# A change to a kernel

A Trainium2 kernel in raw Bass. Each change is traced through the code before it is run; then its result is given, and at the end why.

## The inputs

From the reference program:

~~~python
kernel_name = 'mk_seq_preln_d1_jaxref_r4_9e9750'
~~~

The reference program's inputs, by name, type and shape:

~~~text
L0_attn_X: float32 [2, 2048, 256]
L0_attn_Wq: float32 [256, 256]
L0_attn_Wv: float32 [256, 256]
L0_attn_q_norm_w: float32 [16, 16]
L0_attn_v_norm_w: float32 [16, 16]
L0_ffn_Wg: float32 [256, 32]
L0_ffn_W1: float32 [32, 256, 128]
L0_ffn_W2: float32 [32, 128, 256]
L0_ffn_W3: float32 [32, 256, 128]
L0_ffn_Ws1: float32 [256, 256]
L0_ffn_Ws2: float32 [256, 256]
L0_ffn_Ws3: float32 [256, 256]
~~~

## The kernel

This version passes the check below. Parts that the changes do not touch are left out, as marked.

~~~python
from contextlib import ExitStack
import concourse.bass as bass
from concourse import mybir
F32 = mybir.dt.float32
BF16 = mybir.dt.bfloat16
I32 = mybir.dt.int32
U32 = mybir.dt.uint32
ALU = mybir.AluOpType
ACT = mybir.ActivationFunctionType
AX_X = mybir.AxisListType.X
P = 128
LN_EPS = 1e-5
RMS_EPS = 1e-8
TOP_K = 4
# ... lines 15 to 20 left out
def pipelined(eng, n, unroll, lead, depth, step, before_loop=None):
    def peeled(i):
        def tile_of(skew):
            return Tile(i - skew, (i - skew) % 4, i // unroll) if 0 <= i - skew < n else None
        step(tile_of)
    def looped(r, k):
        def tile_of(skew):
            return Tile(r * unroll + (k - skew), (k - skew) % unroll if unroll == 4 else (k - skew) % 2, r)
        step(tile_of)
    assert lead % unroll == 0 and n % unroll == 0
    for i in range(lead):
        peeled(i)
    if before_loop is not None:
        before_loop()
    with eng.Fori(lead // unroll, n // unroll) as r:
        for k in range(unroll):
            looped(r, k)
    for i in range(n, n + depth):
        peeled(i)
def wait(eng, sem, count, most=None):
    if isinstance(count, int):
        if count <= 0:
            return
        if most is not None:
            count = min(count, most)
    eng.wait_ge(sem, count)
def wait_at_ends(eng, sem, count, most=None):
    if isinstance(count, int):
        wait(eng, sem, count, most)
def build(nc, X, Wq, Wv, q_norm_w, v_norm_w, Wg, W1, W2, W3, Ws1, Ws2, Ws3, out):
    B, L, D = X.shape
    H, d = q_norm_w.shape
    E = Wg.shape[1]
    F = W1.shape[2]
    FS = Ws1.shape[1]
    T = B * L
    NT = T // P
    NTB = L // P
    KC = D // P
# ... lines 60 to 64 left out
    NJ = PAIRS // P + E
# ... lines 66 to 71 left out
    with ctx:
# ... lines 73 to 90 left out
        ident = sb("ident", [P, P])
        tri = sb("tri", [P, P])
        keep = sb("keep", [P, NT + 2])
        wqc = sb("wqc", [P, KC])
        wvc = sb("wvc", [P, KC])
        wg = sb("wg", [P, KC, E])
# ... lines 97 to 99 left out
        head_mask = sb("head_mask", [P, KC, P])
        tri_bf = sb("tri_bf", [P, P], BF16)
        ones_bf = sb("ones_bf", [P, P], BF16)
        eidx_i = sb("eidx_i", [P, NJ // 4], I32)
        eidx = sb("eidx", [P, NJ // 4])
        ebase = sb("ebase", [P, E])
        pair_i = sb("pair_i", [P, NT * TOP_K], I32)
        pair_all = sb("pair_all", [P, NT, TOP_K])
        st = sb("st", [P, 6])
        mv1 = sb("mv1", [P, 2, 2])
        rs1 = sb("rs1", [P, 2])
        st2 = sb("st2", [P, 6])
        mv2 = sb("mv2", [P, 2, 2])
        rs2 = sb("rs2", [P, 2])
        ss = sb("ss", [P, 2, 2 * H])
# ... lines 115 to 125 left out
        w_raw = sb("w_raw", [P, KC * P])
        w_bd = sb("w_bd", [P, 2, KC * P])
        lg = sb("lg", [P, 2, E])
        m8 = sb("m8", [P, 8])
        nmx = sb("nmx", [P, 2])
        ex = sb("ex", [P, 2, E])
        se = sb("se", [P, 2])
        rin = sb("rin", [P, 1])
        prob = sb("prob", [P, E])
        t8 = sb("t8", [P, 8])
        ix = sb("ix", [P, 8], U32)
        ixf = sb("ixf", [P, TOP_K])
        oh = sb("oh", [P, TOP_K, E])
        ohr = sb("ohr", [P, TOP_K, E])
        mask = sb("mask", [P, 2, E], BF16)
        mcum = sb("mcum", [P, 2, E], BF16)
        rk = sb("rk", [P, E])
        place = sb("place", [P, E])
        pos = sb("pos", [P, TOP_K])
        posi = sb("posi", [P, 2, TOP_K], I32)
        pid = sb("pid", [P, 2, TOP_K])
        posi_all = sb("posi_all", [P, NT, TOP_K], I32)
        wts = sb("wts", [P, NT, TOP_K])
# ... lines 149 to 155 left out
        sq = part(512)
        qm = part(512).rearrange("p (r g l) -> p r g l", r=2, g=2)
        qn = part(512).rearrange("p (b c) -> p b c", b=2)
        qT = part(256).rearrange("p (g l) -> p g l", g=2)
        vp = part(2 * NP_ * 3 * d).rearrange("p (b n k e) -> p b n k e", b=2, n=NP_, k=3)
        xn = part(512).rearrange("p (b c) -> p b c", b=2)
        xnT = part(512).rearrange("p (b g m) -> p b g m", b=2, g=2)
        oT = part(512).rearrange("p (b g l) -> p b g l", b=2, g=2)
        xn2 = part(512).rearrange("p (b c) -> p b c", b=2)
        x2T = part(512).rearrange("p (b g l) -> p b g l", b=2, g=2)
        wqv = part(KC * 512).rearrange("p (k c) -> p k c", k=KC)
# ... lines 167 to 209 left out
        pT0, pT1, pQV, pO = pb("pT0"), pb("pT1"), pb("pQV"), pb("pO")
        pS = [pb(f"pS{j}") for j in range(4)]
# ... lines 212 to 220 left out
        S = {n: sem(n) for n in names}
        stored = [sem(f"stored{b}") for b in range(2)]
        scattered = [sem(f"scattered{b}") for b in range(2)]
# ... lines 224 to 228 left out
        lead_a = 8
        POOL_CONSTS = 27
        def settled(eng, sem, count):
            wait(eng, sem, count)
            if not isinstance(count, int):
                eng.sem_inc(passed[eng.engine], 1)
        block = ctx.enter_context(nc.Block())
        @block.sync
        def _(sp):
            sp.dma_start(xall[:, 0:lead_a, :], x_tiles[:, 0:lead_a, :]).then_inc(S["x_first"], 16)
# ... lines 239 to 244 left out
            sp.dma_start(wg[:], Wg.rearrange("(k p) e -> p k e", p=P)).then_inc(S["wg_in"], 16)
            sp.dma_start(xall[:, lead_a:NT, :], x_tiles[:, lead_a:NT, :]).then_inc(S["x_rest"], 16)
# ... lines 247 to 255 left out
            def step(tile_of):
                if (a := tile_of(3)) is not None:
                    wait(sp, S["xn2_done"], a.t + 1)
                    sp.dma_start(xn2_rows.rearrange("(t p) c -> t p c", p=P)[bass.ds(a.t, 1)].rearrange("a p c -> (a p) c"),
                                 xn2[:, a.b, :]).then_inc(stored[a.b], 16)
            pipelined(sp, NT, 2, lead_a, 5, step)
            sp.wait_ge(S["o_ps"], NT)
            sp.wait_ge(S["ot_ps"], NT)
            sp.wait_ge(S["logits_ps"], NT)
            for b in range(2):
                sp.wait_ge(stored[b], 16 * NT // 2)
# ... lines 267 to 273 left out
            def out_step(tile_of):
                if (a := tile_of(0)) is not None:
                    wait(sp, S["summed"], a.t + 1)
                    sp.dma_start(out_tiles[bass.ds(a.t, 1)].rearrange("a p c -> (a p) c"),
                                 xall[:, bass.ds(a.t, 1), :].rearrange("p a c -> p (a c)")).then_inc(final[a.b], 16)
            pipelined(sp, NT, 2, 2, 0, out_step)
            for b in range(2):
                sp.wait_ge(final[b], 16 * NT // 2)
        @block.gpsimd
        def _(pool):
            def pool_wait(sem, count, most=None):
                settled(pool, sem, count)
            pool.memset(pad, float(PAIRS)).then_inc(S["consts_pool"], 1)
# ... lines 287 to 316 left out
            chain(pool.memset(w_bd[:], 0.0))
            chain(pool.memset(vp, 0.0))
            chain(pool.memset(mcum[:], 0.0))
# ... lines 320 to 323 left out
            pool.wait_ge(S["lists_padded"], 16)
            def scatter(a, k):
                pool.indirect_dma_start(out=lists, out_offset=bass.IndirectOffsetOnAxis(ap=posi[:, a.b, k:k + 1], axis=0),
                                        in_=pid[:, a.b, k:k + 1], in_offset=None).then_inc(scattered[a.b], 16)
            def step(tile_of):
                if (a := tile_of(0)) is not None:
                    pool_wait(S["mean1"], a.t + 1)
                    pool_wait(S["xn_done"], a.t - 1)
                    pool.tensor_scalar(var1[:], mv1[:, a.b, 1:2], LN_EPS, None, ALU.add).then_inc(S["var1_done"], 1)
# ... lines 333 to 339 stand in the diff
                    pool_wait(S["pid_done"], a.t + 1)
# ... lines 341 to 357 stand in the diff
                    pool.tensor_tensor(gg[:], guess[:], guess[:], ALU.mult).then_inc(S["gg_done"], 1)
                    pool_wait(S["msq_done"], a.t + 1)
                    pool_wait(S["gg_done"], a.t + 1)
                    pool.tensor_tensor(mgg[:], msq[:], gg[:], ALU.mult).then_inc(S["mgg_done"], 1)
                    pool_wait(S["mgg_done"], a.t + 1)
# ... lines 363 to 375 stand in the diff
            for n, rows_n in enumerate((P, NJ - P)):
                pool.indirect_dma_start(out=lj[0:rows_n, n, :], out_offset=None, in_=lists_blocks,
                                        in_offset=bass.IndirectOffsetOnAxis(ap=blk_i[0:rows_n, n:n + 1], axis=0)
                                        ).then_inc(S["tab_lj_in"], 16)
            pool.wait_ge(S["tab_done"], 1)
            def expert_step(tile_of):
                if (a := tile_of(1)) is not None:
                    pool_wait(S["xT_ps"], a.t - 3)
                    pool_wait(S["bcopy"], a.t + 1)
                    pool.indirect_dma_start(out=xg[:, a.ring, :], out_offset=None, in_=xn2_rows,
                                            in_offset=bass.IndirectOffsetOnAxis(ap=tok_b[:, a.ring:a.ring + 1], axis=0)
                                            ).then_inc(gathered[a.ring], 16)
            pipelined(pool, NJ, 4, 8, 8, expert_step)
# ... lines 389 to 391 left out
            def rows_step(tile_of):
                if (a := tile_of(0)) is not None:
                    pool_wait(S["summed"], a.t - 3)
                    pool_wait(S["rcopy"], a.t + 1)
                    for k in range(TOP_K):
                        pool.indirect_dma_start(out=rows[:, a.ring, k, :], out_offset=None, in_=y_rows,
                                                in_offset=bass.IndirectOffsetOnAxis(ap=row_b[:, a.ring, k:k + 1], axis=0)
                                                ).then_inc(rows_in[a.ring], 16)
            pipelined(pool, NT, 4, 4, 0, rows_step)
        @block.scalar
        def _(act):
            for k in range(KC):
# ... lines 404 to 426 stand in the diff
                        for g in range(KC):
# ... lines 428 to 470 stand in the diff
                    wait(act, S["xT_ps"], a.t + 1)
                    wait(act, S["hb_ps"], a.t - 1)
                    act.copy(xgT[:, a.b], pT0[:, 0:D].rearrange("p (g m) -> p g m", g=KC)).then_inc(S["xT_done"], 1)
                if (a := tile_of(5)) is not None:
                    wait(act, S["hb_ps"], a.t + 1)
                    wait(act, S["ge_done"], a.t - 1)
                    act.activation(sge[:, a.b, :], pS[a.b][:, 0:F], ACT.Silu).then_inc(S["sge_done"], 1)
                if (a := tile_of(6)) is not None:
                    wait(act, S["y_ps"], a.t + 1)
                    wait(act, put[a.ring], (a.t - a.ring) * 4)
                    act.copy(y[:, a.ring, :], pS[2 + a.b][:, 0:D]).then_inc(S["y_done"], 1)
            pipelined(act, NJ, 4, 8, 8, expert_step)
            for b in range(4):
                act.wait_ge(put[b], 16 * NJ // 4)
            def shared_step(tile_of):
                if (a := tile_of(0)) is not None:
                    for m in range(FC):
                        wait(act, S["h_ps"], FC * a.t + m + 1)
                        wait(act, S["gsh_done"], FC * (a.t - 1) + m + 1)
                        act.activation(sg[:, m, :], pS[2 * m][:], ACT.Silu).then_inc(S["silu_done"], 1)
            pipelined(act, NG, 2, 2, 1, shared_step)
        @block.tensor
        def _(pe):
            pe.wait_ge(S["w_in"], 32)
            pe.wait_ge(S["consts_pool"], POOL_CONSTS)
            for k in range(KC):
                for n, w in enumerate((wq_in, wv_in)):
                    for o in range(KC):
                        at = n * D + o * P
                        last = pe.transpose((pT0, pT1)[k][:, at:at + P], w[:, o, k * P:(k + 1) * P], ident[:])
                last.then_inc(S["wt_ps"], 1)
            pe.wait_ge(S["wt_done"], KC)
# ... lines 503 to 513 stand in the diff
                        pe.matmul(pO[:, g * P:(g + 1) * P], w_bd[:, a.b, g * P:(g + 1) * P], qT[:, g, :],
                                  start=(g == 0), stop=False, skip_group_check=True)
                    for g in range(KC):
                        for r in range(2):
                            for j in range(4):
                                last = pe.matmul(pO[32 * j:32 * j + 32, g * P:(g + 1) * P],
# ... lines 520 to 596 stand in the diff
            pe.wait_ge(S["tab_blk"], 1)
            for n in range(2):
                last = pe.matmul(pT1[0:1, n * P:(n + 1) * P], ejc[:, n:n + 1], ident[:], start=True, stop=True)
            last.then_inc(S["erow_ps"], 1)
            pe.wait_ge(S["tab_lj_in"], 32)
            pe.transpose(pT0[:, 0:P], lj[:, 0, :], ident[:])
            pe.transpose(pT0[:, P:NJ], lj[0:NJ - P, 1, :], ident[0:NJ - P, 0:NJ - P]).then_inc(S["tab_ps"], 1)
            pe.wait_ge(S["tab_done"], 1)
# ... lines 605 to 607 left out
            pe.wait_ge(S["masked"], 2 * NT)
            number = [pe.alloc_register(f"expert{n}") for n in range(4)]
            def load_number(a):
                pe.reg_load(number[a.ring], erow[0:1, bass.ds(a.t, 1)])
            def expert_of(a):
                return nc.s_assert_within(pe.snap(number[a.ring]), 0, E - 1, skip_runtime_bounds_check_because="the table holds experts 0 .. E-1 only")
            def expert_step(tile_of):
                if (a := tile_of(4)) is not None:
                    wait(pe, gathered[a.ring], (a.t - a.ring) * 4 + 16)
                    wait(pe, S["xT_done"], a.t)
                    for g in range(KC):
                        last = pe.transpose(pT0[:, g * P:(g + 1) * P], xg[:, a.ring, g * P:(g + 1) * P], ident[:])
                    last.then_inc(S["xT_ps"], 1)
                if (a := tile_of(6)) is not None:
                    wait(pe, S["ge_done"], a.t + 1)
                    wait(pe, S["gT_done"], a.t)
                    pe.transpose(pT1[:, 0:P], ge[:, a.b, :], ident[:]).then_inc(S["gT_ps"], 1)
                if (a := tile_of(5)) is not None:
# ... lines 626 to 628 left out
                    for k in range(KC):
                        last = pe.matmul(pS[a.b][:, 0:2 * F], xgT[:, a.b, k, :],
                                         w13[:, bass.ds(e, 1), k, :, :].rearrange("p a n f -> p (a n f)"),
                                         start=(k == 0), stop=(k == KC - 1))
                    last.then_inc(S["hb_ps"], 1)
# ... lines 634 to 645 left out
            def shared_step(tile_of):
                if (a := tile_of(0)) is not None:
                    for m in range(FC):
                        wait(pe, S["gsh_done"], FC * (a.t - 1) + m + 1)
                        for n in range(2):
                            for k in range(KC):
                                last = pe.matmul(pS[2 * m + n][:], ws13[:, k, n, m * P:(m + 1) * P],
                                                 x2T_all[:, k, bass.ds(a.t * TG, TG)], start=(k == 0), stop=(k == KC - 1))
                        last.then_inc(S["h_ps"], 1)
                if (a := tile_of(1)) is not None:
                    wait(pe, S["gsh_done"], FC * (a.t + 1))
                    for q in range(TG // P):
                        wait(pe, S["z_done"], 4 * a.t + q - 1)
                        for m in range(FC):
                            last = pe.matmul((pQV, pO)[q % 2][:, 0:D], gsh[:, a.b, m, q * P:(q + 1) * P], ws2[:, m, :],
                                             start=(m == 0), stop=(m == FC - 1))
                        last.then_inc(S["z_ps"], 1)
            pipelined(pe, NG, 2, 4, 1, shared_step)
        @block.vector
        def _(dve):
# ... lines 666 to 674 left out
            chain(dve.tensor_scalar(par_f[:, 0:1], par_f[:, 1:2], -1.0, 1.0, ALU.mult, ALU.add))
            chain(dve.tensor_copy(eidx[:], eidx_i[:]))
            chain(dve.tensor_copy(pair_all[:].rearrange("p t k -> p (t k)"), pair_i[:]))
            chain(dve.tensor_scalar(ebase[:], eidx[:, 0:E], float(T), None, ALU.mult))
            for r in range(2):
                chain(dve.tensor_scalar(mwq[:, r, :], wqc[:], par_f[:, r:r + 1], None, ALU.mult))
            for g in range(KC):
                chain(dve.tensor_scalar(head_mask[:, g, :], head_mask[:, g, :], wqc[:, g:g + 1], None, ALU.mult))
            chain(dve.tensor_copy(jc[:], jc_i[:]))
# ... lines 684 to 690 stand in the diff
                    dve.tensor_tensor(qn[:, a1.b, :].rearrange("p (h e) -> p h e", e=d), pQV[:, 0:D].rearrange("p (h e) -> p h e", e=d),
                                      rr[:, a1.b, 0:H].unsqueeze(2).to_broadcast([P, H, d]), ALU.mult).then_inc(S["qn_done"], 1)
                    wait(dve, S["o_ps"], a1.t - 1)
# ... lines 694 to 800 stand in the diff
                ins.then_inc(S["tabs"], 1)
                dve.wait_ge(S["tabs"], r[0])
            dve.wait_ge(S["cnt_ps"], 1)
            tab(dve.tensor_scalar(cnt_i[:], pT1[:, 0:E], float(P - 1), None, ALU.add))
            tab(dve.tensor_scalar(nt_i[:], cnt_i[:], 7, None, ALU.logical_shift_right))
            tab(dve.tensor_copy(ntf[:], nt_i[:]))
            tab(dve.tensor_tensor_scan(endt[:], ones_f[:], ntf[:], 0.0, ALU.mult, ALU.add))
            for n in range(2):
                tab(dve.tensor_scalar(behind[:, n, :], endt[:], jc[:, n:n + 1], None, ALU.is_le))
            tab(dve.tensor_reduce(ej[:], behind[:], AX_X, ALU.add))
            tab(dve.tensor_tensor(bnt[:], behind[:], ntf[:].unsqueeze(1).to_broadcast([P, 2, E]), ALU.mult))
            tab(dve.tensor_reduce(stj[:], bnt[:], AX_X, ALU.add))
            tab(dve.tensor_tensor(jrel[:], jc[:], stj[:], ALU.subtract))
            tab(dve.scalar_tensor_tensor(out=blk[:], in0=ej[:], scalar=float(NBE), in1=jrel[:], op0=ALU.mult, op1=ALU.add))
            tab(dve.tensor_scalar(blk_i[:], blk[:], float(NB), None, ALU.min))
            tab(dve.tensor_scalar(ejc[:], ej[:], float(E - 1), None, ALU.min))
# ... lines 817 to 830 left out
            dve.tensor_copy(erow[:], pT1[0:1, 0:256]).then_inc(S["erow_done"], 1)
# ... lines 832 to 836 left out
            def expert_step(tile_of):
                if (a := tile_of(0)) is not None and a.ring == 0:
                    wait(dve, S["row_tab"], a.turn)
                    dve.tensor_scalar(moved[:], place_ef[:], eidx[:, bass.ds(a.turn, 1)], shift[:, bass.ds(a.turn, 1)],
                                      ALU.is_equal, ALU.mult).then_inc(S["moved_done"], 1)
                if (a := tile_of(0)) is not None and a.ring == 2:
                    wait(dve, S["moved_done"], a.turn + 1)
                    dve.tensor_tensor(rowf[:], rowf[:], moved[:], ALU.add).then_inc(S["row_tab"], 1)
                if (a := tile_of(0)) is not None:
                    wait(dve, gathered[a.ring], (a.t - a.ring) * 4)
                    dve.tensor_copy(tok_b[:, a.ring:a.ring + 1], tok_i[:, bass.ds(a.t, 1)]).then_inc(S["bcopy"], 1)
                if (a := tile_of(6)) is not None:
                    wait(dve, S["gT_ps"], a.t + 1)
                    wait(dve, S["y_ps"], a.t - 1)
                    dve.tensor_copy(geT[:, a.b, :], pT1[:, 0:P]).then_inc(S["gT_done"], 1)
                if (a := tile_of(5)) is not None:
                    wait(dve, S["sge_done"], a.t + 1)
                    wait(dve, S["gT_ps"], a.t - 1)
                    dve.tensor_tensor(ge[:, a.b, :], sge[:, a.b, :], pS[a.b][:, F:2 * F], ALU.mult).then_inc(S["ge_done"], 1)
# ... lines 856 to 860 left out
            def group_step(tile_of):
                if (a := tile_of(0)) is not None:
                    for m in range(FC):
                        wait(dve, S["silu_done"], FC * a.t + m + 1)
                        wait(dve, S["z_ps"], QT_ * (a.t - 1))
                        dve.tensor_tensor(gsh[:, a.b, m, :], sg[:, m, :], pS[2 * m + 1][:], ALU.mult).then_inc(S["gsh_done"], 1)
                if (a := tile_of(1)) is not None:
                    for q in range(QT_):
# ... lines 869 to 871 left out
                        dve.tensor_tensor(xt, xt, (pQV, pO)[q % 2][:, 0:D], ALU.add).then_inc(S["z_done"], 1)
                        wait(dve, S["z_done"], t + 1)
                        wait(dve, rows_in[q], 16 * TOP_K * (a.t + 1))
                        for k in range(TOP_K):
# ... lines 876 to 878 left out
                            if k < TOP_K - 1:
                                ins.then_inc(S["added"], 1)
                                wait(dve, S["added"], (TOP_K - 1) * t + k + 1)
# ... lines 882 to 905 left out
~~~

## The check

Each version is built for the chip and then run in the instruction-level simulator with its race detector on. The run must end, and the outputs must be finite and agree with the reference within bounds. A version can fail by a data race, a semaphore race, a deadlock, NaN or inf, wrong values, a read of memory that it has not written, or a refusal by the build. The simulator fills memory that was never written with NaN and refuses most reads of bytes that still belong to an earlier tile.

## Change 1, to the kernel above

~~~diff
--- before.py
+++ after.py
@@ -333,7 +333,7 @@
                     pool_wait(S["var1_done"], a.t + 1)
                     pool.tensor_tensor(rs1[:, a.b:a.b + 1], var1[:], minus_half[:], ALU.pow
                                        ).then_inc(S["rstd1"], 1)
-                if (a := tile_of(5)) is not None:
+                if (a := tile_of(6)) is not None:
                     pool_wait(scattered[a.b], (a.t - a.b) * 32, None)
                     pool.tensor_copy(pid[:, a.b, :], pair_all[:, bass.ds(a.t, 1), :].rearrange("p a k -> p (a k)")
                                      ).then_inc(S["pid_done"], 1)
@@ -341,17 +341,14 @@
                     pool_wait(S["pos_done"], a.t + 1)
                     scatter(a, 0)
                     scatter(a, 1)
-                if (a := tile_of(3)) is not None:
+                if (a := tile_of(4)) is not None:
                     pool_wait(S["mean2"], a.t + 1)
                     pool_wait(S["xn2_done"], a.t - 1)
                     pool.tensor_scalar(var2[:], mv2[:, a.b, 1:2], LN_EPS, None, ALU.add).then_inc(S["var2_done"], 1)
                     pool_wait(S["var2_done"], a.t + 1)
                     pool.tensor_tensor(rs2[:, a.b:a.b + 1], var2[:], minus_half[:], ALU.pow
                                        ).then_inc(S["rstd2"], 1)
-                if (a := tile_of(5)) is not None:
-                    scatter(a, 2)
-                    scatter(a, 3)
-                if (a := tile_of(0)) is not None:
+                if (a := tile_of(1)) is not None:
                     pool_wait(S["guess_done"], a.t + 1)
                     pool_wait(S["v_done"], a.t - 1)
                     pool.tensor_scalar(msq[:], ss[:, a.b, :], RMS_EPS, None, ALU.add).then_inc(S["msq_done"], 1)
@@ -363,13 +360,16 @@
                     pool.tensor_scalar(fac[:], mgg[:], -0.5, 1.5, ALU.mult, ALU.add).then_inc(S["fac_done"], 1)
                     pool_wait(S["fac_done"], a.t + 1)
                     pool.tensor_tensor(rr[:, a.b, :], guess[:], fac[:], ALU.mult).then_inc(S["rms_done"], 1)
-                if (a := tile_of(1)) is not None:
+                if (a := tile_of(6)) is not None:
+                    scatter(a, 2)
+                    scatter(a, 3)
+                if (a := tile_of(2)) is not None:
                     for j in range(2):
                         pool_wait(S["s_copied"], 2 * a.t + j + 1)
                         v = s_sb[:, j].rearrange("p g r l -> p (g r) l")
                         pool.affine_select(out=v, in_=v, compare_op=ALU.is_ge, fill=0.0, base=0,
                                            pattern=[[0, 4], [1, P]], channel_multiplier=-1).then_inc(S["masked_pool"], 1)
-            pipelined(pool, NT, 2, lead_a, 5, step)
+            pipelined(pool, NT, 2, lead_a, 6, step)
             pool.wait_ge(S["tab_blk"], 1)
             for b in range(2):
                 pool.wait_ge(scattered[b], 64 * NT // 2)
@@ -404,23 +404,16 @@
                 act.wait_ge(S["wt_ps"], k + 1)
                 act.copy(wqv[:, k, :], (pT0, pT1)[k][:]).then_inc(S["wt_done"], 1)
             def step(tile_of):
-                if (a := tile_of(4)) is not None:
+                if (a := tile_of(5)) is not None:
                     wait(act, S["nmx_done"], a.t + 1)
                     wait(act, S["prob_done"], a.t - 1)
                     act.activation(ex[:, a.b, :], lg[:, a.b, :], ACT.Exp, bias=nmx[:, a.b:a.b + 1], scale=1.0,
                                    accum_out=se[:, a.b:a.b + 1]).then_inc(S["exp_done"], 1)
+                if (a := tile_of(1)) is not None:
+                    wait(act, S["qv_ps"], a.t + 1)
+                    wait(act, S["ss_done"], a.t)
+                    act.activation(sq, pQV[:], ACT.Square, scale=float(d) ** -0.5).then_inc(S["sq_done"], 1)
                 if (a := tile_of(2)) is not None:
-                    wait(act, S["o_ps"], a.t + 1)
-                    wait(act, S["ot_ps"], a.t - 1)
-                    for g in range(KC):
-                        last = act.activation(oT[:, a.b, g, :], pO[:, g * P:(g + 1) * P], ACT.Copy, scale=wvc[:, g:g + 1])
-                    last.then_inc(S["oT_done"], 1)
-                if (a := tile_of(0)) is not None:
-                    wait(act, S["xnT_ps"], a.t + 1)
-                    wait(act, S["qv_ps"], a.t - 1)
-                    wait(act, S["scores_ps"], 4 * (a.t - 1))
-                    act.copy(xnT[:, a.b], pT0[:, 0:D].rearrange("p (g m) -> p g m", g=KC)).then_inc(S["xnT_done"], 1)
-                if (a := tile_of(1)) is not None:
                     wait(act, S["qT_ps"], a.t + 1)
                     wait(act, S["scores_ps"], 4 * a.t)
                     for r in range(2):
@@ -428,43 +421,52 @@
                             last = act.activation(qm[:, r, g, :], pT1[:, g * P:(g + 1) * P], ACT.Copy,
                                                   scale=mwq[:, r, g:g + 1])
                     last.then_inc(S["qm_done"], 1)
-                    wait(act, S["o_ps"], a.t)
-                    act.copy(qT, pT1[:, 0:D].rearrange("p (g m) -> p g m", g=KC)).then_inc(S["qT_done"], 1)
-                if (a := tile_of(0)) is not None:
-                    wait(act, S["qv_ps"], a.t + 1)
-                    wait(act, S["ss_done"], a.t)
-                    act.activation(sq, pQV[:], ACT.Square, scale=float(d) ** -0.5).then_inc(S["sq_done"], 1)
+                if (a := tile_of(1)) is not None:
                     wait(act, S["ss_done"], a.t + 1)
                     act.activation(lnm[:], ss[:, a.b, :], ACT.Ln, bias=eps_col[:]).then_inc(S["ln_done"], 1)
                     wait(act, S["ln_done"], a.t + 1)
                     wait(act, S["rms_done"], a.t)
                     act.activation(guess[:], lnm[:], ACT.Exp, scale=-0.5).then_inc(S["guess_done"], 1)
                 if (a := tile_of(3)) is not None:
+                    wait(act, S["o_ps"], a.t + 1)
+                    wait(act, S["ot_ps"], a.t - 1)
+                    for g in range(KC):
+                        last = act.activation(oT[:, a.b, g, :], pO[:, g * P:(g + 1) * P], ACT.Copy, scale=wvc[:, g:g + 1])
+                    last.then_inc(S["oT_done"], 1)
+                if (a := tile_of(2)) is not None:
+                    wait(act, S["o_ps"], a.t)
+                    act.copy(qT, pT1[:, 0:D].rearrange("p (g m) -> p g m", g=KC)).then_inc(S["qT_done"], 1)
+                if (a := tile_of(4)) is not None:
                     wait(act, S["x2T_ps"], a.t + 1)
                     wait(act, S["logits_ps"], a.t - 1)
-                    src = pT0[:, 0:D].rearrange("p (g m) -> p g m", g=KC)
+                    src = pT0[:, D:2 * D].rearrange("p (g m) -> p g m", g=KC)
                     act.copy(x2T[:, a.b], src)
                     act.copy(x2T_all[:].rearrange("p k (t l) -> p k t l", l=P)[:, :, bass.ds(a.t, 1), :].rearrange("p k a l -> p k (a l)"),
                              src).then_inc(S["x2T_done"], 1)
-                if (a := tile_of(1)) is not None:
+                if (a := tile_of(2)) is not None:
                     for j in range(2):
                         wait(act, S["scores_ps"], 4 * a.t + j + 1)
                         wait(act, S["o_ps"], a.t)
                         act.copy(s_sb[:, j].rearrange("p g r l -> p (g r l)"), pS[j][:]).then_inc(S["s_copied"], 1)
-                if (a := tile_of(4)) is not None:
+                if (a := tile_of(0)) is not None:
+                    wait(act, S["xnT_ps"], a.t + 1)
+                    wait(act, S["qv_ps"], a.t - 1)
+                    wait(act, S["scores_ps"], 4 * (a.t - 1))
+                    act.copy(xnT[:, a.b], pT0[:, D:2 * D].rearrange("p (g m) -> p g m", g=KC)).then_inc(S["xnT_done"], 1)
+                if (a := tile_of(5)) is not None:
                     wait(act, S["rank_ps"], a.t + 1)
                     wait(act, S["placed_done"], a.t)
-                    act.copy(rk[:], pT1[:, 0:E]).then_inc(S["rk_done"], 1)
-                if (a := tile_of(3)) is not None:
+                    act.copy(rk[:], pT1[:, D:D + E]).then_inc(S["rk_done"], 1)
+                if (a := tile_of(4)) is not None:
                     wait(act, S["logits_ps"], a.t + 1)
                     wait(act, S["nmx_done"], a.t - 1)
                     wait(act, S["exp_done"], a.t - 1)
-                    act.copy(lg[:, a.b, :], pO[:, D:D + E]).then_inc(S["lg_done"], 1)
+                    act.copy(lg[:, a.b, :], pT1[:, D + E:D + 2 * E]).then_inc(S["lg_done"], 1)
             act.wait_ge(S["wc_in"], 64)
             act.wait_ge(S["consts_pool"], POOL_CONSTS)
             act.wait_ge(S["consts_dve"], 8)
             act.preload_act_table_set("natural_log_exp_and_others")
-            pipelined(act, NT, 2, lead_a, 5, step)
+            pipelined(act, NT, 2, lead_a, 6, step)
             act.preload_act_table(ACT.Silu)
             def expert_step(tile_of):
                 if (a := tile_of(4)) is not None:
@@ -503,11 +505,28 @@
             pe.wait_ge(S["consts_dve"], 5)
             pe.wait_ge(S["wg_in"], 16)
             def step(tile_of):
+                if (a := tile_of(1)) is not None:
+                    wait(pe, S["xnT_done"], a.t + 1)
+                    wait(pe, S["v_done"], a.t)
+                    for k in range(KC):
+                        last = pe.matmul(pQV[:], xnT[:, a.b, k, :], wqv[:, k, :], start=(k == 0), stop=(k == KC - 1))
+                    last.then_inc(S["qv_ps"], 1)
+                if (a := tile_of(4)) is not None:
+                    wait(pe, S["oT_done"], a.t + 1)
+                    wait_at_ends(pe, S["x2_done"], a.t)
+                    for g in range(KC):
+                        last = pe.transpose(pO[:, D + g * P:D + (g + 1) * P], oT[:, a.b, g, :], ident[:])
+                    last.then_inc(S["ot_ps"], 1)
                 if (a := tile_of(2)) is not None:
+                    wait(pe, S["qn_done"], a.t + 1)
+                    wait(pe, S["qT_done"], a.t)
+                    for g in range(KC):
+                        last = pe.transpose(pT1[:, g * P:(g + 1) * P], qn[:, a.b, g * P:(g + 1) * P], ident[:])
+                    last.then_inc(S["qT_ps"], 1)
+                if (a := tile_of(3)) is not None:
                     wait(pe, S["qT_done"], a.t + 1)
                     wait(pe, S["state_done"], a.t)
-                    wait(pe, S["oT_done"], a.t)
-                    wait(pe, S["lg_done"], a.t - 1)
+                    wait_at_ends(pe, S["oT_done"], a.t)
                     wait(pe, S["masked"], 2 * a.t + 2)
                     wait(pe, S["masked_pool"], 2 * a.t + 2)
                     for g in range(KC):
@@ -520,77 +539,49 @@
                                                  vp[:, a.b, 4 * g + j, r:r + 2, :], s_sb[:, j, g, r, :],
                                                  start=False, stop=(r == 1), skip_group_check=True)
                     last.then_inc(S["o_ps"], 1)
-                if (a := tile_of(3)) is not None:
-                    wait(pe, S["oT_done"], a.t + 1)
-                    wait(pe, S["rk_done"], a.t - 1)
-                    wait_at_ends(pe, S["qT_done"], a.t + 2, NT)
-                    wait_at_ends(pe, S["x2_done"], a.t)
-                    for g in range(KC):
-                        last = pe.transpose(pT1[:, g * P:(g + 1) * P], oT[:, a.b, g, :], ident[:])
-                    last.then_inc(S["ot_ps"], 1)
-                if (a := tile_of(0)) is not None:
-                    wait(pe, S["xn_done"], a.t + 1)
-                    wait(pe, S["x2T_done"], a.t - 3)
-                    wait_at_ends(pe, S["xnT_done"], a.t)
-                    wait_at_ends(pe, S["raw_done"], a.t - 1)
-                    for g in range(KC):
-                        last = pe.transpose(pT0[:, g * P:(g + 1) * P], xn[:, a.b, g * P:(g + 1) * P], ident[:])
-                    last.then_inc(S["xnT_ps"], 1)
-                if (a := tile_of(1)) is not None:
-                    wait(pe, S["qn_done"], a.t + 1)
-                    wait(pe, S["x2_done"], a.t - 1)
-                    wait_at_ends(pe, S["qT_done"], a.t)
-                    for g in range(KC):
-                        last = pe.transpose(pT1[:, g * P:(g + 1) * P], qn[:, a.b, g * P:(g + 1) * P], ident[:])
-                    last.then_inc(S["qT_ps"], 1)
+                if (a := tile_of(2)) is not None:
                     wait(pe, S["v_done"], a.t + 1)
-                    wait(pe, S["xnT_done"], a.t + 2, NT)
-                    wait_at_ends(pe, S["x2T_done"], a.t - 2)
+                    wait(pe, S["raw_done"], a.t)
                     for g in range(KC):
                         last = pe.matmul(pT0[:, g * P:(g + 1) * P], xn[:, a.b, g * P:(g + 1) * P],
                                          vp[:, a.b, 4 * g:4 * g + 4, 0:3:2, :], start=True, stop=True)
                     last.then_inc(S["state_ps"], 1)
-                if (a := tile_of(0)) is not None:
-                    wait(pe, S["xnT_done"], a.t + 1)
-                    wait(pe, S["v_done"], a.t)
-                    for k in range(KC):
-                        last = pe.matmul(pQV[:], xnT[:, a.b, k, :], wqv[:, k, :], start=(k == 0), stop=(k == KC - 1))
-                    last.then_inc(S["qv_ps"], 1)
-                if (a := tile_of(1)) is not None:
                     wait(pe, S["qm_done"], a.t + 1)
-                    wait(pe, S["masked"], 2 * a.t)
-                    wait(pe, S["s_copied"], 2 * a.t)
+                    wait_at_ends(pe, S["masked"], 2 * a.t)
+                    wait_at_ends(pe, S["s_copied"], 2 * a.t)
                 for g in range(KC):
-                    if (a := tile_of(1)) is not None:
+                    if (a := tile_of(2)) is not None:
                         for j in range(4):
                             last = pe.matmul(pS[j][:, g * 256:(g + 1) * 256], xnT[32 * j:32 * j + 32, a.b, g, :],
                                              qm[32 * j:32 * j + 32, :, g, :], start=(g == 0), stop=True,
                                              skip_group_check=True)
                             if g == KC - 1:
                                 last.then_inc(S["scores_ps"], 1)
-                    if g == 0 and (a := tile_of(3)) is not None:
+                    if g == 0 and (a := tile_of(4)) is not None:
                         wait(pe, S["xn2_done"], a.t + 1)
-                        wait(pe, S["raw_done"], a.t + 3, NT)
                         wait_at_ends(pe, S["x2T_done"], a.t)
                         for c in range(KC):
-                            last = pe.transpose(pT0[:, c * P:(c + 1) * P], xn2[:, a.b, c * P:(c + 1) * P], ident[:])
+                            last = pe.transpose(pT0[:, D + c * P:D + (c + 1) * P], xn2[:, a.b, c * P:(c + 1) * P], ident[:])
                         last.then_inc(S["x2T_ps"], 1)
-                if (a := tile_of(4)) is not None:
+                if (a := tile_of(0)) is not None:
+                    wait(pe, S["xn_done"], a.t + 1)
+                    wait(pe, S["x2T_done"], a.t - 3)
+                    for g in range(KC):
+                        last = pe.transpose(pT0[:, D + g * P:D + (g + 1) * P], xn[:, a.b, g * P:(g + 1) * P], ident[:])
+                    last.then_inc(S["xnT_ps"], 1)
+                if (a := tile_of(5)) is not None:
                     wait(pe, S["mask_done"], a.t + 1)
                     wait(pe, S["mcum_done"], a.t)
-                    wait(pe, S["qT_done"], a.t + 4, NT)
-                    wait_at_ends(pe, S["x2_done"], a.t + 2, NT)
                     wait_at_ends(pe, S["rk_done"], a.t)
-                    pe.matmul(pT1[:, 0:E], tri_bf[:], mask[:, a.b, :], start=True, stop=False)
-                    pe.matmul(pT1[:, 0:E], ones_bf[:], mcum[:, a.b, :], start=False, stop=True).then_inc(S["rank_ps"], 1)
-                if (a := tile_of(3)) is not None:
+                    pe.matmul(pT1[:, D:D + E], tri_bf[:], mask[:, a.b, :], start=True, stop=False)
+                    pe.matmul(pT1[:, D:D + E], ones_bf[:], mcum[:, a.b, :], start=False, stop=True).then_inc(S["rank_ps"], 1)
+                if (a := tile_of(4)) is not None:
                     wait(pe, S["x2T_done"], a.t + 1)
-                    wait(pe, S["oT_done"], a.t + 2, NT)
                     wait_at_ends(pe, S["lg_done"], a.t)
                     for k in range(KC):
-                        last = pe.matmul(pO[:, D:D + E], x2T[:, a.b, k, :], wg[:, k, :], start=(k == 0), stop=(k == KC - 1))
+                        last = pe.matmul(pT1[:, D + E:D + 2 * E], x2T[:, a.b, k, :], wg[:, k, :], start=(k == 0), stop=(k == KC - 1))
                     last.then_inc(S["logits_ps"], 1)
-            pipelined(pe, NT, 2, lead_a, 5, step)
+            pipelined(pe, NT, 2, lead_a, 6, step)
             pe.wait_ge(S["mcum_done"], NT)
             pe.wait_ge(S["rk_done"], NT)
             pe.matmul(pT1[:, 0:E], ones_bf[:], mcum[:, NT % 2, :], start=True, stop=True).then_inc(S["cnt_ps"], 1)
@@ -684,7 +675,100 @@
             def x_tile(a):
                 return xall[:, bass.ds(a.t, 1), :].rearrange("p a c -> p (a c)")
             def step(tile_of):
-                a0, a1, a3, a4, a5 = (tile_of(s) for s in (0, 1, 3, 4, 5))
+                a0, a1, a2, a4, a5, a6 = (tile_of(s) for s in (0, 1, 2, 4, 5, 6))
+                if a0 is not None:
+                    dve.bn_stats(st[:], x_tile(a0)).then_inc(S["stats1"], 1)
+                if a6 is not None:
+                    wait(dve, S["rk_done"], a6.t + 1)
+                    dve.tensor_tensor(place[:], rk[:], ebase[:], ALU.add).then_inc(S["placed_done"], 1)
+                if a5 is not None:
+                    settled(dve, S["lg_done"], a5.t + 1)
+                    dve.max(m8[:], lg[:, a5.b, :]).then_inc(S["max_done"], 1)
+                if a0 is not None:
+                    settled(dve, S["stats1"], a0.t + 1)
+                    dve.bn_aggr(mv1[:, a0.b, :], st[:]).then_inc(S["mean1"], 1)
+                if a6 is not None:
+                    wait(dve, S["placed_done"], a6.t + 1)
+                    dve.tensor_tensor(ohr[:], oh[:], place[:].unsqueeze(1).to_broadcast([P, TOP_K, E]), ALU.mult
+                                      ).then_inc(S["place_done"], 1)
+                if a5 is not None:
+                    wait(dve, S["max_done"], a5.t + 1)
+                    wait(dve, S["exp_done"], a5.t - 1)
+                    dve.tensor_scalar(nmx[:, a5.b:a5.b + 1], m8[:, 0:1], -1.0, None, ALU.mult).then_inc(S["nmx_done"], 1)
+                if a6 is not None:
+                    wait(dve, S["place_done"], a6.t + 1)
+                    dve.tensor_reduce(pos[:], ohr[:], AX_X, ALU.add).then_inc(S["pos_kept"], 1)
+                if a6 is not None:
+                    wait(dve, S["pos_kept"], a6.t + 1)
+                    wait(dve, scattered[a6.b], (a6.t - a6.b) * 32)
+                    dve.tensor_copy(posi[:, a6.b, :], pos[:]).then_inc(S["pos_done"], 1)
+                    dve.tensor_copy(posi_all[:, bass.ds(a6.t, 1), :].rearrange("p a k -> p (a k)"), pos[:])
+                if a5 is not None:
+                    t1 = a5.t + 1
+                    wait(dve, S["exp_done"], t1)
+                    dve.reciprocal(rin[:], se[:, a5.b:a5.b + 1]).then_inc(S["rin_done"], 1)
+                if a4 is not None:
+                    wait(dve, S["ot_ps"], a4.t + 1)
+                    dve.tensor_tensor(x_tile(a4), x_tile(a4), pO[:, D:2 * D], ALU.add).then_inc(S["x2_done"], 1)
+                if a1 is not None:
+                    wait(dve, S["sq_done"], a1.t + 1)
+                    wait(dve, S["rms_done"], a1.t - 1)
+                    dve.tensor_reduce(ss[:, a1.b, :], sq.rearrange("p (h e) -> p h e", e=d), AX_X, ALU.add
+                                      ).then_inc(S["ss_done"], 1)
+                if a5 is not None:
+                    wait(dve, S["rin_done"], t1)
+                    dve.tensor_scalar(prob[:], ex[:, a5.b, :], rin[:], None, ALU.mult).then_inc(S["prob_done"], 1)
+                if a4 is not None:
+                    settled(dve, S["x2_done"], a4.t + 1)
+                    dve.bn_stats(st2[:], x_tile(a4)).then_inc(S["stats2"], 1)
+                if a5 is not None:
+                    settled(dve, S["prob_done"], t1)
+                    dve.max(t8[:], prob[:]).then_inc(S["top_done"], 1)
+                if a4 is not None:
+                    settled(dve, S["stats2"], a4.t + 1)
+                    dve.bn_aggr(mv2[:, a4.b, :], st2[:]).then_inc(S["mean2"], 1)
+                if a5 is not None:
+                    settled(dve, S["top_done"], t1)
+                    dve.max_index(ix[:], t8[:], prob[:]).then_inc(S["ix_done"], 1)
+                    dve.tensor_copy(wts[:, bass.ds(a5.t, 1), :].rearrange("p a k -> p (a k)"), t8[:, 0:TOP_K])
+                if a5 is not None:
+                    wait(dve, S["ix_done"], t1)
+                    dve.tensor_copy(ixf[:], ix[:, 0:TOP_K]).then_inc(S["ixf_done"], 1)
+                if a2 is not None:
+                    wait(dve, S["state_ps"], a2.t + 1)
+                    dve.scalar_tensor_tensor(out=w_raw[:], in0=w_raw[:], scalar=keep[:, bass.ds(a2.t, 1)], in1=pT0[:, 0:D],
+                                             op0=ALU.mult, op1=ALU.add).then_inc(S["raw_done"], 1)
+                if a5 is not None:
+                    wait(dve, S["ixf_done"], t1)
+                    dve.tensor_tensor(oh[:], eidx[:, 0:E].unsqueeze(1).to_broadcast([P, TOP_K, E]),
+                                      ixf[:].unsqueeze(2).to_broadcast([P, TOP_K, E]), ALU.is_equal).then_inc(S["oh_done"], 1)
+                if a2 is not None:
+                    wait(dve, S["raw_done"], a2.t + 1)
+                    wait(dve, S["o_ps"], a2.t)
+                    dve.scalar_tensor_tensor(out=w_bd[:, 1 - a2.b, :], in0=w_raw[:], scalar=keep[:, bass.ds(a2.t + 1, 1)],
+                                             in1=head_mask[:].rearrange("p g c -> p (g c)"), op0=ALU.mult, op1=ALU.mult
+                                             ).then_inc(S["state_done"], 1)
+                if a5 is not None:
+                    wait(dve, S["oh_done"], t1)
+                    with nc.allow_low_precision("0 and 1 are exact"):
+                        dve.tensor_reduce(mask[:, a5.b, :], oh[:].rearrange("p k e -> p e k"), AX_X, ALU.add
+                                          ).then_inc(S["mask_done"], 1)
+                if a0 is not None:
+                    wait(dve, S["rstd1"], a0.t + 1)
+                    wait(dve, S["state_ps"], a0.t - 1)
+                    dve.tensor_scalar(xn[:, a0.b, :], x_tile(a0), mv1[:, a0.b, 0:1], rs1[:, a0.b:a0.b + 1],
+                                      ALU.subtract, ALU.mult).then_inc(S["xn_done"], 1)
+                if a4 is not None:
+                    wait(dve, S["rstd2"], a4.t + 1)
+                    wait(dve, S["x2T_ps"], a4.t - 1)
+                    wait(dve, stored[a4.b], (a4.t - a4.b) * 8)
+                    dve.tensor_scalar(xn2[:, a4.b, :], x_tile(a4), mv2[:, a4.b, 0:1], rs2[:, a4.b:a4.b + 1],
+                                      ALU.subtract, ALU.mult).then_inc(S["xn2_done"], 1)
+                if a5 is not None:
+                    wait(dve, S["mask_done"], t1)
+                    wait(dve, S["rank_ps"], a5.t)
+                    dve.tensor_tensor(mcum[:, 1 - a5.b, :], mcum[:, a5.b, :], mask[:, a5.b, :], ALU.add
+                                      ).then_inc(S["mcum_done"], 1)
                 if a1 is not None:
                     wait(dve, S["rms_done"], a1.t + 1)
                     wait(dve, S["qT_ps"], a1.t - 1)
@@ -694,107 +778,14 @@
                     dve.tensor_tensor(vp[:, a1.b, :, 0:3:2, :], pQV[:, D:2 * D].rearrange("p (n r e) -> p n r e", r=2, e=d),
                                       rr[:, a1.b, H:2 * H].rearrange("p (n r) -> p n r", r=2).unsqueeze(3).to_broadcast([P, NP_, 2, d]),
                                       ALU.mult).then_inc(S["v_done"], 1)
-                if a0 is not None:
-                    dve.bn_stats(st[:], x_tile(a0)).then_inc(S["stats1"], 1)
-                if a5 is not None:
-                    wait(dve, S["rk_done"], a5.t + 1)
-                    dve.tensor_tensor(place[:], rk[:], ebase[:], ALU.add).then_inc(S["placed_done"], 1)
-                if a4 is not None:
-                    settled(dve, S["lg_done"], a4.t + 1)
-                    dve.max(m8[:], lg[:, a4.b, :]).then_inc(S["max_done"], 1)
-                if a0 is not None:
-                    settled(dve, S["stats1"], a0.t + 1)
-                    dve.bn_aggr(mv1[:, a0.b, :], st[:]).then_inc(S["mean1"], 1)
-                if a5 is not None:
-                    wait(dve, S["placed_done"], a5.t + 1)
-                    dve.tensor_tensor(ohr[:], oh[:], place[:].unsqueeze(1).to_broadcast([P, TOP_K, E]), ALU.mult
-                                      ).then_inc(S["place_done"], 1)
-                if a4 is not None:
-                    wait(dve, S["max_done"], a4.t + 1)
-                    wait(dve, S["exp_done"], a4.t - 1)
-                    dve.tensor_scalar(nmx[:, a4.b:a4.b + 1], m8[:, 0:1], -1.0, None, ALU.mult).then_inc(S["nmx_done"], 1)
-                if a5 is not None:
-                    wait(dve, S["place_done"], a5.t + 1)
-                    dve.tensor_reduce(pos[:], ohr[:], AX_X, ALU.add).then_inc(S["pos_kept"], 1)
-                if a0 is not None:
-                    wait(dve, S["rstd1"], a0.t + 1)
-                    wait(dve, S["state_ps"], a0.t - 1)
-                    dve.tensor_scalar(xn[:, a0.b, :], x_tile(a0), mv1[:, a0.b, 0:1], rs1[:, a0.b:a0.b + 1],
-                                      ALU.subtract, ALU.mult).then_inc(S["xn_done"], 1)
-                if a5 is not None:
-                    wait(dve, S["pos_kept"], a5.t + 1)
-                    wait(dve, scattered[a5.b], (a5.t - a5.b) * 32)
-                    dve.tensor_copy(posi[:, a5.b, :], pos[:]).then_inc(S["pos_done"], 1)
-                    dve.tensor_copy(posi_all[:, bass.ds(a5.t, 1), :].rearrange("p a k -> p (a k)"), pos[:])
-                if a4 is not None:
-                    t1 = a4.t + 1
-                    wait(dve, S["exp_done"], t1)
-                    dve.reciprocal(rin[:], se[:, a4.b:a4.b + 1]).then_inc(S["rin_done"], 1)
-                if a3 is not None:
-                    wait(dve, S["ot_ps"], a3.t + 1)
-                    dve.tensor_tensor(x_tile(a3), x_tile(a3), pT1[:, 0:D], ALU.add).then_inc(S["x2_done"], 1)
-                if a4 is not None:
-                    wait(dve, S["rin_done"], t1)
-                    dve.tensor_scalar(prob[:], ex[:, a4.b, :], rin[:], None, ALU.mult).then_inc(S["prob_done"], 1)
-                if a3 is not None:
-                    settled(dve, S["x2_done"], a3.t + 1)
-                    dve.bn_stats(st2[:], x_tile(a3)).then_inc(S["stats2"], 1)
-                if a4 is not None:
-                    settled(dve, S["prob_done"], t1)
-                    dve.max(t8[:], prob[:]).then_inc(S["top_done"], 1)
-                if a3 is not None:
-                    settled(dve, S["stats2"], a3.t + 1)
-                    dve.bn_aggr(mv2[:, a3.b, :], st2[:]).then_inc(S["mean2"], 1)
-                if a4 is not None:
-                    settled(dve, S["top_done"], t1)
-                    dve.max_index(ix[:], t8[:], prob[:]).then_inc(S["ix_done"], 1)
-                    dve.tensor_copy(wts[:, bass.ds(a4.t, 1), :].rearrange("p a k -> p (a k)"), t8[:, 0:TOP_K])
-                if a1 is not None:
-                    wait(dve, S["state_ps"], a1.t + 1)
-                    dve.scalar_tensor_tensor(out=w_raw[:], in0=w_raw[:], scalar=keep[:, bass.ds(a1.t, 1)], in1=pT0[:, 0:D],
-                                             op0=ALU.mult, op1=ALU.add).then_inc(S["raw_done"], 1)
-                if a4 is not None:
-                    wait(dve, S["ix_done"], t1)
-                    dve.tensor_copy(ixf[:], ix[:, 0:TOP_K]).then_inc(S["ixf_done"], 1)
-                if a1 is not None:
-                    wait(dve, S["raw_done"], a1.t + 1)
-                    wait(dve, S["o_ps"], a1.t)
-                    dve.scalar_tensor_tensor(out=w_bd[:, 1 - a1.b, :], in0=w_raw[:], scalar=keep[:, bass.ds(a1.t + 1, 1)],
-                                             in1=head_mask[:].rearrange("p g c -> p (g c)"), op0=ALU.mult, op1=ALU.mult
-                                             ).then_inc(S["state_done"], 1)
-                if a4 is not None:
-                    wait(dve, S["ixf_done"], t1)
-                    dve.tensor_tensor(oh[:], eidx[:, 0:E].unsqueeze(1).to_broadcast([P, TOP_K, E]),
-                                      ixf[:].unsqueeze(2).to_broadcast([P, TOP_K, E]), ALU.is_equal).then_inc(S["oh_done"], 1)
-                if a3 is not None:
-                    wait(dve, S["rstd2"], a3.t + 1)
-                    wait(dve, S["x2T_ps"], a3.t - 1)
-                    wait(dve, stored[a3.b], (a3.t - a3.b) * 8)
-                    dve.tensor_scalar(xn2[:, a3.b, :], x_tile(a3), mv2[:, a3.b, 0:1], rs2[:, a3.b:a3.b + 1],
-                                      ALU.subtract, ALU.mult).then_inc(S["xn2_done"], 1)
-                if a4 is not None:
-                    wait(dve, S["oh_done"], t1)
-                    with nc.allow_low_precision("0 and 1 are exact"):
-                        dve.tensor_reduce(mask[:, a4.b, :], oh[:].rearrange("p k e -> p e k"), AX_X, ALU.add
-                                          ).then_inc(S["mask_done"], 1)
-                if a0 is not None:
-                    wait(dve, S["sq_done"], a0.t + 1)
-                    wait(dve, S["rms_done"], a0.t - 1)
-                    dve.tensor_reduce(ss[:, a0.b, :], sq.rearrange("p (h e) -> p h e", e=d), AX_X, ALU.add
-                                      ).then_inc(S["ss_done"], 1)
-                if a4 is not None:
-                    wait(dve, S["mask_done"], t1)
-                    wait(dve, S["rank_ps"], a4.t)
-                    dve.tensor_tensor(mcum[:, 1 - a4.b, :], mcum[:, a4.b, :], mask[:, a4.b, :], ALU.add
-                                      ).then_inc(S["mcum_done"], 1)
-                if a1 is not None:
+                if a2 is not None:
                     for j in (2, 3):
-                        wait(dve, S["scores_ps"], 4 * a1.t + j + 1)
-                        wait(dve, S["o_ps"], a1.t)
+                        wait(dve, S["scores_ps"], 4 * a2.t + j + 1)
+                        wait(dve, S["o_ps"], a2.t)
                         dve.tensor_tensor(s_sb[:, j].rearrange("p g r l -> p (g r) l"), pS[j][:].rearrange("p (n l) -> p n l", l=P),
                                           tri[:].unsqueeze(1).to_broadcast([P, 4, P]), ALU.mult).then_inc(S["masked"], 1)
             dve.wait_ge(S["x_first"], 16)
-            pipelined(dve, NT, 2, lead_a, 5, step, lambda: dve.wait_ge(S["x_rest"], 16))
+            pipelined(dve, NT, 2, lead_a, 6, step, lambda: dve.wait_ge(S["x_rest"], 16))
             r = [0]
             def tab(ins, done="tabs"):
                 r[0] += 1
~~~

### Trace

1. Hunks in order.
 - Pool: the skews rise by one (guess 1, rstd2 4, scatter 6, affine_select 2), scatters 2 and 3 move later, and the depth becomes 6.
 - ACT: the step is reordered. xnT and x2T are read from `pT0[:, D:2 * D]`, rk from `pT1[:, D:D + E]`, lg from `pT1[:, D + E:D + 2 * E]`.
 - PE: the step is reordered. ot moves from pT1 to `pO[:, D + g * P:...]`, logits from pO to pT1. Several waits are dropped.
 - DVE: reordered, with skews 0, 1, 2, 4, 5, 6. x2 now reads `pO[:, D:2 * D]`.

2. Sizes. `qT = part(256)` for KC=2 gives D=256. The start-up transposes reach column 511 of pT0, so D:2D fits a 2 KiB bank. `keep` has NT+2 columns, and `a2.t + 1` reaches NT at most. `looped` computes parity as `(k - skew) % 2`, which is right for skew 6. The printed lines bring no new operand kinds.

3. Is there a deadlock in a middle trip i?
 - PE begins with qv(i-1), which needs xnT_done i and v_done i-1, both from trip i-1.
 - ot(i-4), qT(i-2) and o(i-3) need results of trip i-1.
 - Scores need qm(i-2). ACT reaches it after exp(i-5), which needs nmx(i-5), early on DVE, and lg(i-5) from trip i-1.
 - DVE raw needs state_ps, issued by PE before the qm wait. xn2(i-4) needs rstd2; Pool reaches that after pos_done(i-6), which DVE gives early.
 - x2T, xnT, rank and logits follow.
 No cycle appears. The first trips drop branches and add the `wait_at_ends` waits, which concern earlier tiles, and the last trips run out at i=NT+5, which covers skew 6.

4. Are the SBUF rings safe?
 - xn(i) overwrites xn(i-2). `wait(dve, S["state_ps"], a0.t - 1)` asks for i-1, so state(i-2) is done.
 - xnT(i) waits for scores_ps 4(i-1), through tile i-2.
 - vp(i-1) waits for o_ps i-2, so o(i-3) has read its slot.
 - w_bd written by tile i-2 goes to the slot that o(i-3) reads, after `wait(dve, S["o_ps"], a2.t)`.
 - mcum waits for rank_ps i-5, so rank(i-6) has read the slot.
 - oh is rewritten for i-5 after ohr and pos_kept of i-6.
 Each is closed by its quoted wait.

5. pT0: three users share one bank, with state in 0:D and xnT and x2T in D:2D. Can x2T(i-4) be written while DVE reads state(i-2)? The explicit `raw_done` wait is gone. DVE, however, waits for raw_done i-1 before w_bd and writes xn2(i-4) after that, and PE waits for xn2_done i-3. The order is carried. xnT(i) likewise follows xn_done and `wait(pe, S["x2T_done"], a.t - 3)`. State(i-2) follows qv, which waited for xnT_done i. pT0 stays serial across its whole bank.

6. pO now holds o in 0:D and ot in D:2D, one bank and all quadrants. The sequence in trip i is:
 - `wait(pe, S["oT_done"], a.t + 1)`, then the transposes of ot(i-4) into D:2D, which raise ot_ps to i-3.
 - PE goes on to qT(i-2) in pT1, then o(i-3) into `pO[:, g * P:(g + 1) * P]`.
 - DVE, on ot_ps i-3, runs `dve.tensor_tensor(x_tile(a4), x_tile(a4), pO[:, D:2 * D], ALU.add)`.
 What holds o(i-3) back until that read is complete?

7. The waits of o(i-3), in numbers for i=10, tile 7:
 - qT_done ≥ 8: the ACT copy of tile 7, made in trip 9.
 - state_done ≥ 7: w_bd of tile 6, made on DVE in trip 8.
 - masked ≥ 16: tile 7, the end of DVE's trip 9.
 - masked_pool ≥ 16: Pool's trip 9.
 - oT_done by `wait_at_ends`, which does nothing inside the loop.
 The wait of qT(8) before it is qn_done ≥ 9, also from DVE's trip 9. The x2 read of tile 6 belongs to DVE's trip 10, and none of these waits for it. No wait reaches x2_done 7. The only x2_done wait on PE is `wait_at_ends(pe, S["x2_done"], a.t)` before ot; it concerns the previous tile and only the peeled trips.

8. Do the peeled trips close it? At i=4, ot(0) raises ot_ps to 1 and o(1) is the next pO write. Its wait_at_ends asks for oT_done 1, an ACT event. x2_done 1 is not asked for. The pair is open from the first tile.

9. Do disjoint columns excuse it? In bytes, yes: 0:D and D:2D do not meet, and clearing the written bits leaves the data. The Trainium skill's page "PSUM — Partial Sum Buffer" says otherwise for banks: a TensorE write and a VectorE read of one bank and quadrant at the same time collide even at disjoint columns, and the hardware does not arbitrate. The old code kept this rule for the same bank. It had `wait(pe, S["oT_done"], a.t + 2, NT)` before logits in D:D+E and `wait(pe, S["lg_done"], a.t - 1)` before o in 0:D, neither of which protects any byte. The change deletes both and gives ot no successor to them.

10. The overlap in time is likely as well. Between ot_ps and the first o matmul PE has only two transposes, while DVE must notice the semaphore and stream 256 fp32 columns. DVE may also reach x2 late, because `exp_done` of the current trip stands ahead of it.

11. pT1: qT in 0:D, rank and logits above it, all read by ACT. Is qT(i-2) held behind lg(i-5), the last ACT copy of trip i-1? Its waits are qn_done i-1 and qT_done i-2, and both ACT producers come before rk and lg in ACT's order. qv's xnT_done i also precedes them. That is a second same-bank pair left open. Rank against the qT copy is ordered in the loop by xnT's wait on x2T_done, since ACT copies qT before x2T. At i=NT there is no xnT, and the dropped `wait(pe, S["qT_done"], a.t + 4, NT)` leaves that pair open too.

12. The remaining banks. pQV is rewritten only after v_done, and Square comes before that through ss and rms. pS is guarded in the loop, because o(i-3) waited for both masked counters and the Pool select follows s_copied; the peeled trips use wait_at_ends. Both hold.

13. Weighing. Rings, counts and progress hold up, so values and termination look sound at byte level. The open point is bank sharing: the PE write of o against DVE's read of ot in pO is met first, at trip 4, followed by qT against rk and lg in pT1. The forecast is a PSUM bank conflict reported as a data race. The doubt is that all conflicting columns are disjoint, so a detector that looks only at bytes would let the version through.

Verdict before the run: it fails with a data race (chance of passing: 39 in 100).

### Result

The version failed with a data race.

~~~text
PsumBankConflict: PSUM bank conflict (core 0): DVE READ(pO) and the earlier PE WRITE(pO) both use PSUM bank 3, partitions 0-31, and nothing orders them: the earlier instruction is PE instruction #72 and engine DVE is only synchronized with PE instructions through #68.
Prior Instruction I-1785 :  PE Matmult out=[dt.float32@pO_set+128:[[512, 128], [1, 128]]] in=[dt.float32@w2_set+3712:[[8192, 128], [1, 128]], dt.float32@w_bd_set+384:[[512, 128], [1, 128]]] start_tensor_calc=False stop_tensor_calc=False tile_size=(128, 128) tile_position=(0, 0) 
Current Instruction I-3147 : DVE TensorTensor wait:S[ot_ps]>=1 out=[dt.float32@xall_set:[[8192, 128], [1, 256]]] in=[dt.float32@xall_set:[[8192, 128], [1, 256]], dt.float32@pO_set+256:[[512, 128], [1, 256]]] op=AluOpType.add  update:S[x2_done]++1
~~~

## Trying a fix

Steps 6 to 8: I-1785 writes `o` columns from 128 in bank 3; I-3147, at `ot_ps` 1, reads columns from 256. `o` needs `x2_done`. Step 11's pT1 pairs need `lg_done` and `qT_done`; logits against the `rk` read, missed there, needs `rk_done`.

~~~diff
--- before.py
+++ after.py
@@ -520,4 +520,5 @@
                 if (a := tile_of(2)) is not None:
                     wait(pe, S["qn_done"], a.t + 1)
+                    wait(pe, S["lg_done"], a.t - 2)
                     wait(pe, S["qT_done"], a.t)
                     for g in range(KC):
@@ -528,4 +529,5 @@
                     wait(pe, S["state_done"], a.t)
                     wait_at_ends(pe, S["oT_done"], a.t)
+                    wait(pe, S["x2_done"], a.t)
                     wait(pe, S["masked"], 2 * a.t + 2)
                     wait(pe, S["masked_pool"], 2 * a.t + 2)
@@ -574,4 +576,5 @@
                     wait(pe, S["mcum_done"], a.t)
                     wait_at_ends(pe, S["rk_done"], a.t)
+                    wait(pe, S["qT_done"], a.t + 4, NT)
                     pe.matmul(pT1[:, D:D + E], tri_bf[:], mask[:, a.b, :], start=True, stop=False)
                     pe.matmul(pT1[:, D:D + E], ones_bf[:], mcum[:, a.b, :], start=False, stop=True).then_inc(S["rank_ps"], 1)
@@ -579,4 +582,5 @@
                     wait(pe, S["x2T_done"], a.t + 1)
                     wait_at_ends(pe, S["lg_done"], a.t)
+                    wait(pe, S["rk_done"], a.t)
                     for k in range(KC):
                         last = pe.matmul(pT1[:, D + E:D + 2 * E], x2T[:, a.b, k, :], wg[:, k, :], start=(k == 0), stop=(k == KC - 1))
~~~

The four waits put every PE write to pO and pT1 after the preceding read of that bank, and `ot` of the next trip inherits the `x2_done` order. Each awaited event depends only on PE work issued earlier, so no cycle should form; the cap at NT keeps the last `qT_done` count reachable. The remaining risk is a bank or buffer order resting on left-out lines, which seems small. Chance of passing: 86 in 100.

The patched version passed the check.

The run confirms that the patched version ends with the right values and no reported conflict; it was not run on a chip. The patch cures the fault and keeps the new skews and bank layout. It gives up the overlap of `o` with the add, of `qT` with the `lg` copy and of logits with the `rk` copy. Inside the loop the `qT_done` wait repeats order that `x2T_done` carries. The three pT1 waits were not tested alone.

## Why change 1 failed

The rule is exclusion by bank and quadrant. The Trainium skill's PSUM page measures TensorE writes against VectorE reads as colliding even at disjoint columns, so an overlap on a chip raises an error and can corrupt the read. Before the change ot went to pT1, and pO's other tenant, logits, was held off by `oT_done, a.t + 2` and `lg_done, a.t - 1`.

The trace in hindsight. The forecast was right. Steps 6 to 9 decided it.

Step 11 is false in "both ACT producers": `qn_done` is incremented by `dve.tensor_tensor`; of the two waits, just `qT_done` comes from ACT. Its finding still stands, because the printed waits do not reach `lg_done` of tile i-5. The step also leaves out a third pair in pT1: logits(i-4) is written while ACT may still read rank(i-5).

The result settles the doubt in step 13: between two engines in PSUM the checker judges by bank and quadrant, even where the columns are disjoint. No run showed the pT1 conflicts, since the first run stopped earlier and the patched version orders them with `lg_done, a.t - 2`, `qT_done, a.t + 4, NT` and `rk_done, a.t`.

To carry over. When a change moves a PSUM result into another tile's bank, check that each later PE write to that bank in the same quadrants is ordered, by its own wait or by a chain of waits, after the reader of the moved result, and that the moved write is ordered after the readers of the bank's other results, even where columns are disjoint.
